# A change to a kernel

A Trainium2 kernel in raw Bass. Each change is traced through the code before it is run; then its result is given, and at the end why.

## The kernel

This version passes the check below. Parts that the changes do not touch are left out, as marked.

~~~python
from contextlib import ExitStack
from itertools import accumulate
import concourse.bass as bass
from concourse import mybir
F32 = mybir.dt.float32
BF16 = mybir.dt.bfloat16
F32R = mybir.dt.float32r
ALU = mybir.AluOpType
ACT = mybir.ActivationFunctionType
AX_X = mybir.AxisListType.X
P = 128
BANK = 512
EPS = 1e-5
HEADS = 16
class Chain:
    def __init__(self, engine, sem, done=0):
        self.engine, self.sem, self.done = engine, sem, done
    def __call__(self, instruction):
        self.done = self.done + 1
        instruction.then_inc(self.sem, 1)
        self.engine.wait_ge(self.sem, self.done)
def attention_and_butterfly_ffn(nc, x, w_qkv, b_qk_columns, b_v, w_exp, b_exp, up_planes, up_bias_columns, down_planes,
                                w_con_t, b_con, down_bias, out):
    B, N, D = x.shape
    HD = D // HEADS
    KD = D // P
    TILES = B * N // P
    CT = BANK // P
    CHUNKS = TILES // CT
    HID = w_exp.shape[1]
    HT = HID // P
    STAGES = up_planes.shape[0]
    PAIRS = HID // 2
    QB = 2048
    SUPER = B * N * HEADS // QB
    QG = QB // BANK
    QT = QB // P
    KT = N // P
    PARTS = 2
    ROWS = 3 * HD
    VW = 32
    MAX_PARTS = 2
    HALF_N = N // 2
    HALF_P = P // 2
    UNITS = KT // 2
    EXPS = QG * KT
    PIECES = N // BANK
    TILES_ALL = SUPER * QT
    UNITS_ALL = SUPER * UNITS
    TURN_TILE = 1
    AHEAD = QT + 3
    COLUMNS = PIECES - 1
    PAIRS_OF_TILE = PIECES // 2
    PAIRED = QT + TURN_TILE
    WEIGHT_OPS = 36
    LOWEST = -3.4e38
    q_dram = nc.dram_tensor("q_parts", [PARTS, B * D, N], F32, kind="Internal").ap()
    k_dram = nc.dram_tensor("k_parts", [PARTS, B * D, N], F32, kind="Internal").ap()
    diff_dram = nc.dram_tensor("k_difference_parts", [PARTS, B * D, BANK], F32, kind="Internal").ap()
    v_dram = nc.dram_tensor("v_columns", [B * HEADS, P, KT, HD], F32, kind="Internal").ap()
    xnt_dram = nc.dram_tensor("xn_transposed", [P, KD, B * N], F32, kind="Internal").ap()
    x_tiles = x.rearrange("b (t p) d -> p (b t) d", p=P)
    out_tiles = out.rearrange("b (t p) d -> p (b t) d", p=P)
    with ExitStack() as ctx:
        before_ffn = ctx.enter_context(ExitStack())
        def sb(name, shape, dt=F32, until=ctx):
            return until.enter_context(nc.sbuf_tensor(name, shape, dt))
        def sem(name):
            return ctx.enter_context(nc.semaphore(name))
        psum = ctx.enter_context(nc.psum_tensor("psum", [P, 8, BANK], F32))
# ... lines 71 to 79 left out
        bias_up = sb("bias_up", [P, 2, HT])
        k_diff = [sb("k_diff0", [P, BANK], F32R, until=before_ffn)]
        prepare = ctx.enter_context(ExitStack())
        def row(vector, n=P):
            return vector.rearrange("(a d) -> a d", a=1).to_broadcast([n, vector.shape[0]])
        k_minus = sb("k_minus", [P, 2, BANK], F32R, until=prepare)
        wqkv = sb("wqkv", [P, KD, 3 * D], until=prepare)
        bqk = sb("bqk", [P, 2 * KD], until=prepare)
        bv = sb("bv", [P, D], until=prepare)
        btail = sb("btail", [P, 2, D], until=prepare)
        stats = sb("stats", [P, 2 * CT, 6], until=prepare)
        mv = sb("mv", [P, 2 * CT, 2], until=prepare)
        std = sb("std", [P, 2, CT], until=prepare)
        rstd = sb("rstd", [P, 2, CT], until=prepare)
        eps = sb("eps", [P, 1], until=prepare)
        wait_slot = sb("wait_slot", [P, 1], until=prepare)
        xn = sb("xn", [P, 2 * CT, D], until=prepare)
        xnt = sb("xnt", [P, 2 * KD, BANK], until=prepare)
        v_sb = sb("v_sb", [P, 2 * HEADS, CT * HD], until=prepare)
        parts = sb("parts", [P, 2 * KD * PARTS, BANK], F32R, until=prepare)
        k_kept = sb("k_kept", [P, KD, BANK], until=prepare)
        diff_parts = sb("diff_parts", [P, KD * PARTS, BANK], F32R, until=prepare)
        s_q = [sem(f"q_rows_loaded{n}") for n in range(4)]
        s_k = [sem(f"k_rows_loaded{n}") for n in range(2)]
        LOADS, K_LOADS = 6, 9
        def load_q(sp, head, half, slot, halves=(0, 1)):
            rows = bass.ds(HD * head, HD)
            for lower in (HALF_P * n for n in halves):
                for first, part in enumerate((0, 0, 1)):
                    src = q_dram[part, rows, QB * half:QB * half + QB]
                    dst = q_rows[slot][lower + HD * first:lower + HD * first + HD, :].bitcast(F32)
                    sp.dma_start(dst, src).then_inc(s_q[slot], 16)
        def load_k(sp, head, slot, halves=(0, 1), difference=True):
            rows = bass.ds(HD * head, HD)
            for half in halves:
                for first, part in enumerate((0, 1, 0)):
                    src = k_dram[part, rows, HALF_N * half:HALF_N * half + HALF_N]
                    lower = HALF_P * half + HD * first
                    sp.dma_start(k_rows[slot][lower:lower + HD, :].bitcast(F32), src).then_inc(s_k[slot], 16)
            for first, part in enumerate((0, 1, 0)) if difference else ():
                lower = HALF_P + HD * first
                sp.dma_start(k_diff[slot][lower:lower + HD, :].bitcast(F32), diff_dram[part, rows, :]).then_inc(s_k[slot], 16)
        ps_xt, ps_qk, ps_v = psum[:, 0:2, :], psum[:, 2:6, :], psum[:, 6:8, :]
        s_w = sem("weights_loaded")
        s_minus = sem("minus_k_made")
        s_ident = sem("ident_made")
        s_x = [sem(f"x_loaded{n}") for n in range(2)]
        s_moments = sem("moments_done")
        s_std = sem("std_done")
        s_rstd = sem("rstd_done")
        s_xn = sem("xn_done")
        s_res = sem("residual_bias_added")
        s_xt_ps = sem("xt_transposed")
        s_xt = sem("xt_copied")
        s_qk_ps = sem("qk_multiplied")
        s_high = sem("high_part_done")
        s_parts = sem("parts_done")
# ... lines 137 to 141 left out
        s_v_ps = sem("v_multiplied")
        s_v = sem("v_done")
        s_parts_out = [sem(f"parts_stored{n}") for n in range(2 * KD)]
        s_v_out = [sem(f"v_stored{n}") for n in range(2)]
        s_xt_out = [sem(f"xt_stored{n}") for n in range(2)]
        def from_chunk(m):
            return ps_qk[:, m, :].rearrange("p (k t) -> p k t", t=QT) if m < KD else ps_qk[:, m, :]
        def in_chunk_order(m, dst):
            return dst.rearrange("p (t k) -> p k t", t=QT) if m < KD else dst
        def chunk_loop(step):
            for c in range(CHUNKS):
                step(c, c // 2, c % 2, min(c, 2), CHUNKS - c)
        IN_ROW = CHUNKS // B
        DIFF_FROM, DIFF_TO = IN_ROW - 2, IN_ROW - 1
        with nc.Block() as block:
            @block.gpsimd
            def _(pool):
                nc.gpsimd.memset(ident[:, :], 0.0).then_inc(s_ident, 1)
                nc.gpsimd.memset(ident_bf[:, :], 0.0).then_inc(s_ident, 1)
                nc.gpsimd.memset(one[:, :], 1.0).then_inc(s_ident, 1)
                nc.gpsimd.memset(eps[:, :], EPS).then_inc(s_ident, 1)
                pool.wait_ge(s_ident, 4)
                for m in (ident, ident_bf):
                    nc.gpsimd.affine_select(out=m[:, :], in_=m[:, :], compare_op=ALU.not_equal, fill=1.0,
                                            base=0, pattern=[[-1, P]], channel_multiplier=1).then_inc(s_ident, 1)
                pool.wait_ge(s_ident, 6)
                pool.wait_ge(s_w, 16 * 5)
                nc.gpsimd.tensor_tensor(btail[:, 0, :], btail[:, 0, :], btail[:, 1, :], ALU.add).then_inc(s_res, 1)
                pool.wait_ge(s_res, 1)
                tail_bias = btail[:, 0, :].unsqueeze(1).to_broadcast([P, CT, D])
                with pool.Fori(0, CHUNKS) as c:
                    pool.wait_ge(s_xn, CT * c + CT)
                    tiles = y[:, bass.ds(CT * c, CT), :]
                    nc.gpsimd.tensor_tensor(tiles, tiles, tail_bias, ALU.add).then_inc(s_res, 1)
            @block.sync
            def _(sp):
                sp.dma_start(y[:, 0:CT, :], x_tiles[:, 0:CT, :]).then_inc(s_x[0], 16)
                sp.dma_start(y[:, CT:2 * CT, :], x_tiles[:, CT:2 * CT, :]).then_inc(s_x[1], 16)
                sp.dma_start(wqkv[:, :, :], w_qkv.rearrange("(k p) n -> p k n", p=P)).then_inc(s_w, 16)
                sp.dma_start(bqk[:, :], b_qk_columns).then_inc(s_w, 16)
                sp.dma_start(bv[:, :], row(b_v)).then_inc(s_w, 16)
                sp.dma_start(btail[:, 0, :], row(b_con)).then_inc(s_w, 16)
                sp.dma_start(btail[:, 1, :], row(down_bias)).then_inc(s_w, 16)
                for c in range(2, 4):
                    sp.wait_ge(s_moments, 2 * CT * (c - 1))
                    sp.dma_start(y[:, CT * c:CT * c + CT, :], x_tiles[:, CT * c:CT * c + CT, :]).then_inc(s_x[c % 2], 16)
                def step(c, i, p, before, left):
                    if left > 4:
                        sp.wait_ge(s_moments, 2 * CT * (c + 3))
                        sp.dma_start(y[:, bass.ds(CT * c + 4 * CT, CT), :],
                                     x_tiles[:, bass.ds(CT * c + 4 * CT, CT), :]).then_inc(s_x[p], 16)
                    b, of_row = c // (CHUNKS // B), c % (CHUNKS // B)
                    sp.wait_ge(s_xt, KD * c + KD)
                    sp.dma_start(xnt_dram[:, :, bass.ds(BANK * c, BANK)], xnt[:, KD * p:KD * p + KD, :]).then_inc(s_xt_out[p], 16)
                    for m in range(2 * KD):
                        sp.wait_ge(s_parts, 2 * KD * c + m + 1)
                        rows = bass.ds(D * b + P * (m % KD), P)
                        dst = (q_dram if m < KD else k_dram)[:, rows, bass.ds(BANK * of_row, BANK)]
                        sp.dma_start(dst.rearrange("n r k -> r n k"), parts[:, PARTS * m:PARTS * m + PARTS, :].bitcast(F32))\
                          .then_inc(s_parts_out[m], 16)
                    if of_row == DIFF_TO:
                        for k in range(KD):
                            sp.wait_ge(s_diff_low, KD * b + k + 1)
                            rows = bass.ds(D * b + P * k, P)
                            sp.dma_start(diff_dram[:, rows, :].rearrange("n r k -> r n k"),
                                         diff_parts[:, PARTS * k:PARTS * k + PARTS, :].bitcast(F32)).then_inc(s_diff_out, 16)
                    sp.wait_ge(s_v, 2 * c + 2)
                    dst = v_dram[bass.ds(HEADS * b, HEADS), :, bass.ds(CT * of_row, CT), :].rearrange("h p t d -> p h (t d)")
                    sp.dma_start(dst, v_sb[:, HEADS * p:HEADS * p + HEADS, :]).then_inc(s_v_out[p], 16)
                    if c == IN_ROW + 1:
                        for m in range(2 * KD):
                            sp.wait_ge(s_parts_out[m], 16 * IN_ROW)
                        sp.wait_ge(s_diff_out, 16 * KD)
                    if c in (IN_ROW + 1, IN_ROW + 2):
                        load_k(sp, 0, 0, halves=(c - IN_ROW - 1,), difference=c == IN_ROW + 2)
                    if c in (IN_ROW + 3, IN_ROW + 4):
                        load_q(sp, 0, 0, 0, halves=(c - IN_ROW - 3,))
                chunk_loop(step)
            @block.scalar
            def _(act):
                def deviation(c, p):
                    act.wait_ge(s_moments, 2 * CT * c + 2 * CT)
                    nc.scalar.activation(std[:, p, :], mv[:, CT * p:CT * p + CT, 1], ACT.Sqrt, bias=eps[:, :]).then_inc(s_std, 1)
                act.wait_ge(s_ident, 6)
                nc.scalar.activation(warm[0:1, 0:1], one[0:1, 0:1], ACT.Sqrt)
                deviation(0, 0)
                deviation(1, 1)
                act.wait_ge(s_xt_ps, 1)
                for k in range(KD):
                    nc.scalar.copy(xnt[:, k, :], ps_xt[:, k, :]).then_inc(s_xt, 1)
                act.wait_ge(s_w, 16 * 5)
                def step(c, i, p, before, left):
                    def copy_next(q):
                        act.wait_ge(s_xt_ps, c + 2)
                        if before:
                            act.wait_ge(s_xt_out[q], 16 * (i + p))
                            act.wait_ge(s_v_ps, 2 * c)
                        for k in range(KD):
                            nc.scalar.copy(xnt[:, KD * q + k, :], ps_xt[:, k, :]).then_inc(s_xt, 1)
                    for m in range(2 * KD):
                        if m == KD and left > 1:
                            copy_next(1 - p)
                        act.wait_ge(s_qk_ps, 2 * KD * c + m + 1)
                        if before:
                            act.wait_ge(s_parts_out[m], 16 * c)
                        nc.scalar.activation(in_chunk_order(m, parts[:, PARTS * m, :]), from_chunk(m),
                                             ACT.Identity, bias=bqk[:, m:m + 1]).then_inc(s_high, 1)
                    if left > 2:
                        deviation(c + 2, p)
                    if left == 1:
                        act.wait_ge(s_k[0], 16 * K_LOADS)
                        for lower in (0, HALF_P):
                            keys = k_rows[0][lower:lower + ROWS, :].rearrange("p (c two k) -> p c two k", two=2, k=BANK)
                            nc.scalar.activation(k_minus[lower:lower + ROWS, :, :], keys[:, :, 1, :], ACT.Copy, scale=-1.0)\
                              .then_inc(s_minus, 1)
                    b, of_row = c // IN_ROW, c % IN_ROW
                    if of_row == DIFF_TO:
                        for k in range(KD):
                            act.wait_ge(s_diff, KD * b + k + 1)
                            if b > 0:
                                act.wait_ge(s_diff_out, 16 * KD * b)
                            nc.scalar.copy(diff_parts[:, PARTS * k, :], k_kept[:, k, :]).then_inc(s_diff_high, 1)
                chunk_loop(step)
            @block.vector
            def _(dve):
                def x_tile(c, t):
                    return y[:, bass.ds(CT * c + t, 1), :].rearrange("p o d -> p (o d)")
                def moments(c, i, p, again=True):
                    dve.wait_ge(s_x[p], 16 * i + 16)
                    if again:
                        dve.wait_ge(s_xn, CT * c - CT)
                    for t in range(CT):
                        nc.vector.bn_stats(stats[:, CT * p + t, :], x_tile(c, t)).then_inc(s_moments, 1)
                    dve.wait_ge(s_moments, 2 * CT * c + CT)
                    nc.vector.memset(wait_slot[:, :], 0.0)
                    for t in range(CT):
                        nc.vector.bn_aggr(mv[:, CT * p + t, :], stats[:, CT * p + t, :]).then_inc(s_moments, 1)
                def normalise(c, p, again=True):
                    dve.wait_ge(s_std, c + 1)
                    if again:
                        dve.wait_ge(s_xt_ps, c - 1)
                    nc.vector.reciprocal(rstd[:, p, :], std[:, p, :]).then_inc(s_rstd, 1)
                    dve.wait_ge(s_rstd, c + 1)
                    for t in range(CT):
                        nc.vector.tensor_scalar(xn[:, CT * p + t, :], x_tile(c, t), mv[:, CT * p + t, 0:1],
                                                rstd[:, p, t:t + 1], ALU.subtract, ALU.mult).then_inc(s_xn, 1)
                for c in range(2):
                    moments(c, 0, c, again=False)
                    normalise(c, c, again=False)
                dve.wait_ge(s_w, 16 * 5)
                bv_pair = bv[:, :].unsqueeze(1).to_broadcast([P, 2, D]).rearrange("p t (h d) -> p t h d", d=HD)
                def low_part(c, m):
                    dve.wait_ge(s_high, 2 * KD * c + m + 1)
                    high = in_chunk_order(m, parts[:, PARTS * m, :].bitcast(F32))
                    nc.vector.scalar_tensor_tensor(in_chunk_order(m, parts[:, PARTS * m + 1, :]), from_chunk(m),
                                                   bqk[:, m:m + 1], high, ALU.add, ALU.subtract).then_inc(s_parts, 1)
                def step(c, i, p, before, left):
                    if left > 2:
                        moments(c + 2, i + 1, p)
                    for m in range(KD):
                        low_part(c, m)
                    if left > 2:
                        normalise(c + 2, p)
                    b, of_row = c // IN_ROW, c % IN_ROW
                    for m in range(KD, 2 * KD):
                        k = m - KD
                        if of_row == DIFF_FROM:
                            dve.wait_ge(s_high, 2 * KD * c + m + 1)
                            nc.vector.tensor_copy(k_kept[:, k, :], ps_qk[:, m, :]).then_inc(s_kept, 1)
                        if of_row == DIFF_TO:
                            dve.wait_ge(s_high, 2 * KD * c + m + 1)
                            dve.wait_ge(s_kept, KD * b + k + 1)
                            nc.vector.tensor_tensor(k_kept[:, k, :], k_kept[:, k, :], ps_qk[:, m, :], ALU.subtract).then_inc(s_diff, 1)
                        low_part(c, m)
                    if of_row == DIFF_TO:
                        for k in range(KD):
                            dve.wait_ge(s_diff_high, KD * b + k + 1)
                            nc.vector.tensor_tensor(diff_parts[:, PARTS * k + 1, :], k_kept[:, k, :],
                                                    diff_parts[:, PARTS * k, :].bitcast(F32), ALU.subtract).then_inc(s_diff_low, 1)
                    if before > 1:
                        dve.wait_ge(s_v_out[p], 16 * i)
                    for t in range(2):
                        dve.wait_ge(s_v_ps, 2 * c + t + 1)
                        dst = v_sb[:, HEADS * p:HEADS * p + HEADS, 2 * HD * t:2 * HD * t + 2 * HD]
                        nc.vector.tensor_tensor(dst.rearrange("p h (t d) -> p t h d", d=HD),
                                                ps_v[:, t, :].rearrange("p (t h d) -> p t h d", t=2, d=HD), bv_pair, ALU.add)\
                          .then_inc(s_v, 1)
                chunk_loop(step)
            @block.tensor
            def _(pe):
                def transposes(c, p, first=False):
                    pe.wait_ge(s_xn, CT * c + CT)
                    if not first:
                        pe.wait_ge(s_xt, KD * c)
                    for k in range(KD):
                        for t in range(CT):
                            last = nc.tensor.transpose(ps_xt[:, k, P * t:P * t + P],
                                                       xn[:, CT * p + t, P * k:P * k + P], ident[:, :])
                    last.then_inc(s_xt_ps, 1)
                pe.wait_ge(s_ident, 6)
                transposes(0, 0, first=True)
                pe.wait_ge(s_w, 16 * 5)
                def step(c, i, p, before, left):
                    pe.wait_ge(s_xt, KD * c + KD)
                    if before:
                        pe.wait_ge(s_parts, 2 * KD * c)
                    for m in range(2 * KD):
                        if m == KD and left > 1:
                            transposes(c + 1, 1 - p)
                        for k in range(KD):
                            last = nc.tensor.matmul(ps_qk[:, m, :], wqkv[:, k, P * m:P * m + P],
                                                    xnt[:, KD * p + k, :], start=(k == 0), stop=(k == KD - 1))
                        last.then_inc(s_qk_ps, 1)
                    if before:
                        pe.wait_ge(s_v, 2 * c)
                    for t in range(CT):
                        for k in range(KD):
                            last = nc.tensor.matmul(ps_v[:, t // 2, (t % 2) * D:(t % 2) * D + D],
                                                    xnt[:, KD * p + k, P * t:P * t + P],
                                                    wqkv[:, k, 2 * D:3 * D], start=(k == 0), stop=(k == KD - 1))
                        if t % 2:
                            last.then_inc(s_v_ps, 1)
                chunk_loop(step)
        prepare.close()
        probs = sb("probs", [P, 4, QG * BANK], until=before_ffn)
        planes = sb("planes", [P, 2, 4, PAIRS], until=before_ffn)
        fold = sb("fold", [P, 3, PAIRS], until=before_ffn)
        v_cols = sb("v_cols", [P, 2 * KT, VW], until=before_ffn)
        q_rows += [sb("q_rows3", [P, QB], F32R, until=before_ffn)]
        k_rows += [sb("k_rows1", [P, HALF_N], F32R, until=before_ffn)]
        k_diff += [sb("k_diff1", [P, BANK], F32R, until=before_ffn)]
        o_t = sb("o_t", [P, QT, VW], until=before_ffn)
        maxima = sb("maxima", [P, 2, QT * COLUMNS], until=before_ffn)
        neg_max = sb("neg_max", [P, QT], until=before_ffn)
        neg_parts = sb("neg_parts", [P, MAX_PARTS * QT], BF16, until=before_ffn)
        neg_rows = sb("neg_rows", [MAX_PARTS * QT, P], F32R, until=before_ffn)
        recip = sb("recip", [P, QT], until=before_ffn)
        spill = sb("spill", [P, 2, BANK], until=before_ffn)
        merged = sb("merged", [P, BANK], BF16, until=before_ffn)
# ... lines 381 to 383 left out
        PIECE = [(1, 0), (1, 1), (0, 0), (1, 2), (0, 1), (0, 2), (1, 3), (0, 3)]
        DIFFERENCE, MERGED = 3, 6
        SCORE = [(r // 2 % 2, 2 * (r // 4) + r % 2) for r in range(2 * QG)]
        LAST_OF_HALF = [max(r for r in range(2 * QG) if SCORE[r][0] == h) for h in range(2)]
# ... lines 388 to 396 left out
        PAIR = [(1, 0), (0, 0), (1, 1), (0, 1)]
# ... lines 398 to 412 left out
        def region(n):
            return psum[:, bank_of[n], :]
        def spilled(n):
            return PAIRS_OF_TILE * PAIRED + n - PAIRED + 1
# ... lines 417 to 419 left out
        s_vc = [sem(f"v_cols_loaded{n}") for n in range(2)]
# ... lines 421 to 436 left out
        FIN = 3
# ... lines 438 to 447 left out
        LAST = UNITS_ALL - UNITS
        def turned_weights(m):
            return psum[:, 4 + m % 3, 0:D]
# ... lines 451 to 456 left out
        with nc.Block() as block:
            @block.gpsimd
            def _(pool):
# ... lines 460 to 477 left out
                def fold_weights(k):
# ... lines 479 to 486 left out
                    def tmp(q):
                        return fold[:, q, :].rearrange("p (n s) -> p n s", s=stride)
# ... lines 489 to 497 left out
                    if k % 6 == 1:
                        nc.gpsimd.tensor_tensor(tmp(1), b, plane(0, 1), mult).then_inc(s_fold, 1)
                        chain.done += 1
                    if k % 6 == 2:
# ... lines 502 to 508 left out
                def scale_and_add(s):
# ... lines 510 to 512 left out
                    dst = y[:, s:s + 1, :].rearrange("p o (t d) -> p (o t) d", d=HD)
                    nc.gpsimd.tensor_tensor(dst, dst, dims, ALU.add).then_inc(s_evac, 1)
                load_planes(0)
                for s in range(SUPER):
                    for k in range(WEIGHT_OPS * s, min(WEIGHT_OPS * s + WEIGHT_OPS, 6 * len(rows_of_turns))):
                        fold_weights(k)
                    scale_and_add(s)
                pool.wait_ge(s_evac, SUPER)
            @block.sync
            def _(sp):
                def load_v(n, slot):
                    src = v_dram[bass.ds(n, 1), :, :, :].rearrange("o p t d -> (o p) t d")
                    sp.dma_start(v_cols[:, KT * slot:KT * slot + KT, 0:HD], src).then_inc(s_vc[slot], 16)
                def place_neg(m):
                    sp.wait_ge(s_region_free, vector_uses[use_of["neg", m]])
                    for lower in (0, HALF_P):
                        dst = q_rows[m % 4][lower + ROWS:lower + ROWS + MAX_PARTS, :].bitcast(F32)
                        sp.dma_start(dst, neg_rows[:, :].bitcast(F32)).then_inc(s_neg_in, 16)
                wait_for_stores(sp)
                load_q(sp, 0, 1, 1)
                sp.wait_ge(s_ones, 1)
                for slot in range(2):
                    for lower in (0, HALF_P):
                        dst = k_rows[slot][lower + ROWS:lower + ROWS + MAX_PARTS, :].bitcast(F32)
                        sp.dma_start(dst, probs[0:MAX_PARTS, 2, :]).then_inc(s_ones_in, 16)
                sp.wait_ge(s_set, 2)
                load_v(0, 0)
                place_neg(0)
                for s in range(SUPER):
                    head, more = s // 2 + 1, s + 2 < SUPER
                    if s > 0:
                        sp.wait_ge(s_exp, EXPS * s)
                    if more:
                        load_q(sp, head, s % 2, (s + 2) % 4)
                    if more and s % 2 == 0:
                        load_k(sp, head, head % 2)
                        if s > 0:
                            sp.wait_ge(s_pv, KT * s)
                        load_v(head, head % 2)
                    if s + 1 < SUPER:
                        place_neg(s + 1)
                sp.dma_start(bias_up[:, 0, :], up_bias_columns).then_inc(s_bup, 16)
                sp.wait_ge(s_neg_in, 2 * 16 * SUPER)
                sp.wait_ge(s_ones_in, 16 * 4)
                for n in range(4):
                    sp.wait_ge(s_q[n], 16 * LOADS * SUPER // 4)
                for n in range(2):
                    sp.wait_ge(s_k[n], 16 * K_LOADS * SUPER // 4)
                    sp.wait_ge(s_vc[n], 16 * SUPER // 4)
            @block.scalar
            def _(act):
                def exp(u, r):
                    half, g = SCORE[r]
                    if g == 0 and u >= 2:
                        act.wait_ge(s_pv, 2 * (u - 2) + half + 1)
                    act.wait_ge(s_score, 2 * QG * u + r + 1)
                    nc.scalar.activation(probs[:, 2 * (u % 2) + half, BANK * g:BANK * g + BANK],
                                         ps_s[:, r % 4, :], ACT.Exp).then_inc(s_exp, 1)
                def rectify_pair(n, i):
                    nth = PAIRS_OF_TILE * n + i
                    act.wait_ge(s_diff_ps, nth + 1)
                    if nth >= QG:
                        act.wait_ge(s_region_free, vector_uses[use_of[(nth - QG) // PAIRS_OF_TILE, "second",
                                                                      (nth - QG) % PAIRS_OF_TILE]])
                    nc.scalar.activation(probs[:, 1, BANK * (nth % QG):BANK * (nth % QG) + BANK],
                                         region(use_of[n, "apart", i]), ACT.Relu).then_inc(s_spilled, 1)
                def rectify(n):
                    act.wait_ge(s_diff_ps, spilled(n))
                    if n >= PAIRED + 2:
                        act.wait_ge(s_region_free, vector_uses[use_of[n - 2, MERGED]])
                    nc.scalar.activation(spill[:, n % 2, :], region(use_of[n, DIFFERENCE]), ACT.Relu).then_inc(s_spilled, 1)
                for n in range(PAIRED):
# ... lines 585 to 636 left out
                def low_part(m):
                    dve.wait_ge(s_fin, FIN * m + 2)
                    nc.vector.tensor_tensor(neg_parts[:, QT:2 * QT], neg_max[:, :], neg_parts[:, 0:QT],
                                            ALU.subtract).then_inc(s_fin, 1)
# ... lines 641 to 704 left out
            def _(pe):
# ... lines 706 to 745 left out
                def neg_to_rows(m):
# ... lines 747 to 749 left out
                    turned = region(use)[0:MAX_PARTS * QT, 0:P // 2].bitcast(BF16)
                    nc.tensor.transpose(turned, neg_parts[:, :], ident_bf[:, :]).then_inc(s_region, 1)
                def score(u, r):
                    if u >= UNITS_ALL:
# ... lines 754 to 761 left out
                    nc.tensor.matmul(ps_s[:, r % 4, :], k_rows[s // 2 % 2][lower:lower + ROWS + MAX_PARTS, key:key + P],
                                     q_rows[s % 4][lower:lower + ROWS + MAX_PARTS, BANK * g:BANK * g + BANK],
                                     start=True, stop=True).then_inc(s_score, 1)
                def sums(u, half):
                    s, at = divmod(u, UNITS)
                    head = s // 2
                    if at == 0 and half == 0:
                        if s > 0:
                            pe.wait_ge(s_o_free, s)
                        pe.wait_ge(s_vc[head % 2], 16 * (head // 2 + 1))
                    pe.wait_ge(s_exp, 2 * QG * u + LAST_OF_HALF[half] + 1)
                    for g in range(QG):
                        last = nc.tensor.matmul(ps_o[VW * g:VW * g + VW, :], v_cols[:, KT * (head % 2) + UNITS * half + at, :],
                                                probs[:, 2 * (u % 2) + half, BANK * g:BANK * g + BANK],
                                                start=(at == 0 and half == 0), stop=(at == UNITS - 1 and half == 1))
                    last.then_inc(s_pv, 1)
                pe.wait_ge(s_k[0], 16 * K_LOADS)
                pe.wait_ge(s_minus, 2)
# ... lines 780 to 782 left out
                def turn_weights(m):
                    if m == 0:
                        pe.wait_ge(s_evac, SUPER - 2)
                        pe.wait_ge(s_region_free, vector_uses[use_of["neg", SUPER - 1]])
                    if m >= 3:
                        pe.wait_ge(s_wt, m - 2)
                    for k in range(KD):
                        last = nc.tensor.transpose(turned_weights(m)[:, P * k:P * k + P], w_down_t[:, k, P * m:P * m + P], ident[:, :])
                    last.then_inc(s_wt_ps, 1)
                def turn_bias():
                    pe.wait_ge(s_wt, HT)
                    for n in range(HT):
                        last = nc.tensor.matmul(psum[:, 4, n:n + 1], w_up[0:1, 2, P * n:P * n + P], one[0:1, 0:1],
                                                start=True, stop=True)
                    last.then_inc(s_bias_ps, 1)
                piece(PAIRED - 1, DIFFERENCE)
                for n in range(PAIRED, AHEAD):
# ... lines 800 to 865 left out
            def _(sp):
                def load(c, p):
                    sp.dma_start(xnt2[:, KD * p:KD * p + KD, :], xnt_dram[:, :, bass.ds(BANK * c, BANK)]).then_inc(s_xnt2[p], 16)
                load(0, 0)
                load(1, 1)
                def step(c, p, more=True):
                    if more:
                        sp.wait_ge(s_xp, c + 1)
                        load(c + 2, p)
                    sp.wait_ge(s_d, c + 1)
                    tiles = bass.ds(CT * c, CT)
                    sp.dma_start(out_tiles[:, tiles, :], y[:, tiles, :]).then_inc(s_out, 16)
                with sp.Fori(0, CHUNKS // 2 - 1) as i:
                    for p in range(2):
                        step(2 * i + p, p)
                for p in range(2):
                    step(CHUNKS - 2 + p, p, more=False)
                sp.wait_ge(s_out, 16 * CHUNKS)
                for p in range(2):
                    sp.wait_ge(s_xnt2[p], 16 * CHUNKS // 2)
            @block.tensor
            def _(pe):
                pe.wait_ge(s_wt, HT)
                pe.wait_ge(s_wu, KD)
                def up(c, i, p, first):
                    pe.wait_ge(s_xp, c + 1)
                    for m in range(HT):
                        if m >= 4:
                            pe.wait_ge(s_h, HT * c + m - 3)
                        elif not first:
                            pe.wait_ge(s_h, HT * c)
                        passes = [(w, x, k) for k in range(KD)
                                  for w, x in ((w_up_high, xn_high), (w_up_low, xn_high), (w_up_high, xn_low))]
                        for n, (w, x, k) in enumerate(passes):
                            last = nc.tensor.matmul(ps_h[:, m % 4, :], w[:, k, P * m:P * m + P], x[:, KD * p + k, :],
                                                    start=(n == 0), stop=(n == len(passes) - 1))
                        last.then_inc(s_h_ps, 1)
                def down(c, p, first):
                    if not first:
                        pe.wait_ge(s_d, c)
                    for m in range(HT):
                        pe.wait_ge(s_h_low, HT * c + m + 1)
                        for t in range(CT):
                            for n, (h, w) in enumerate(((hidden_high, w_down_high), (hidden_low, w_down_high),
                                                        (hidden_high, w_down_low))):
                                last = nc.tensor.matmul(ps_d[:, t, 0:D], h[:, m, P * t:P * t + P], w[:, m, :],
                                                        start=(m == 0 and n == 0), stop=(m == HT - 1 and n == 2))
                    last.then_inc(s_d_ps, 1)
                def step(c, i, p, first):
                    up(c, i, p, first)
                    down(c, p, first)
                ffn_loop(pe, step)
            @block.scalar
            def _(act):
                nc.scalar.activation(warm[0:1, 1:2], one[0:1, 0:1], ACT.Gelu)
                act.wait_ge(s_bias, 1)
                def step(c, i, p, first):
                    for m in range(HT):
                        act.wait_ge(s_h_ps, HT * c + m + 1)
                        if not first or m >= 2:
                            act.wait_ge(s_h_low, HT * c + m - 1)
                        nc.scalar.activation(gelus[:, m % 2, :], ps_h[:, m % 4, :], ACT.Gelu,
                                             bias=bias_up[:, 1, m:m + 1]).then_inc(s_h, 1)
                        act.wait_ge(s_h, HT * c + m + 1)
                        nc.scalar.copy(hidden_high[:, m, :], gelus[:, m % 2, :]).then_inc(s_h_high, 1)
                ffn_loop(act, step)
            @block.vector
            def _(dve):
                def split_xn(c, i, p):
                    slot = slice(KD * p, KD * p + KD)
                    dve.wait_ge(s_xnt2[p], 16 * (i + 1))
                    nc.vector.tensor_copy(xn_high[:, slot, :], xnt2[:, slot, :]).then_inc(s_xp_high, 1)
                    dve.wait_ge(s_xp_high, c + 1)
                    nc.vector.tensor_tensor(xn_low[:, slot, :], xnt2[:, slot, :], xn_high[:, slot, :].bitcast(F32),
                                            ALU.subtract).then_inc(s_xp, 1)
                split_xn(0, 0, 0)
                def step(c, i, p, left):
                    for m in range(HT):
                        dve.wait_ge(s_h_high, HT * c + m + 1)
                        nc.vector.tensor_tensor(hidden_low[:, m, :], gelus[:, m % 2, :], hidden_high[:, m, :].bitcast(F32),
                                                ALU.subtract).then_inc(s_h_low, 1)
                    if left > 1:
                        split_xn(c + 1, i + p, 1 - p)
                    dve.wait_ge(s_d_ps, c + 1)
                    tiles = y[:, bass.ds(CT * c, CT), :]
                    nc.vector.tensor_tensor(tiles, ps_d[:, :, 0:D], tiles, ALU.add).then_inc(s_d, 1)
                with dve.Fori(0, CHUNKS // 2 - 1) as i:
                    for p in range(2):
                        step(2 * i + p, i, p, 2)
                for p in range(2):
                    step(CHUNKS - 2 + p, CHUNKS // 2 - 1, p, 2 - p)
def kernel(L0_attn_x, L0_attn_W_qkv, L0_attn_b_qkv, L0_ffn_W_exp, L0_ffn_b_exp, L0_ffn_up_weights, L0_ffn_up_bias,
# ... lines 958 to 961 left out
    def planes(weights):
        return np.ascontiguousarray(np.asarray(weights).transpose(0, 2, 3, 1))
    def columns(vector):
        return np.asarray(vector).reshape(-1, P).T
    D = L0_attn_x.shape[-1]
    data = {
        "x": np.asarray(L0_attn_x), "w_qkv": np.asarray(L0_attn_W_qkv), "b_qk_columns": columns(L0_attn_b_qkv[:2 * D]),
        "b_v": np.asarray(L0_attn_b_qkv[2 * D:]),
        "w_exp": np.asarray(L0_ffn_W_exp), "b_exp": np.asarray(L0_ffn_b_exp),
        "up_planes": planes(L0_ffn_up_weights), "up_bias_columns": columns(L0_ffn_up_bias),
        "down_planes": planes(L0_ffn_down_weights),
# ... lines 973 to 977 left out
    for name, a in data.items():
        a = np.ascontiguousarray(a)
        arrays[f"in_{name}"] = a
        args.append(nc.dram_tensor(f"in_{name}", a.shape, mybir.dt.from_np(a.dtype), kind="ExternalInput").ap())
    shape = data["x"].shape
    out = nc.dram_tensor("out", shape, F32, kind="ExternalOutput").ap()
# ... lines 984 to 987 left out
~~~

## The check

Each version is built for the chip and then run in the instruction-level simulator with its race detector on. The run must end, and the outputs must be finite and agree with the reference within bounds. A version can fail by a data race, a semaphore race, a deadlock, NaN or inf, wrong values, a read of memory that it has not written, or a refusal by the build. The simulator fills memory that was never written with NaN and refuses most reads of bytes that still belong to an earlier tile. The race detector takes semaphore waits and drains, with what follows from them, as order. Queue order serves between TensorE's matmuls and transposes, except in the row-tile case below; on another engine it does not order a compute instruction's write after an earlier compute instruction's read, whatever the distance. It also counts as data races, when nothing orders them, two engines on one PSUM bank and 32-partition quadrant, reads included; two matmuls from different row tiles of one tiling mode into one bank and quadrant; and two Pool instructions in which different Q7 cores both read or both write the same 16 partitions, the cores being counted from each operand's start partition. A wait on an engine's compute instruction covers its earlier compute instructions. Most reads of SBUF or PSUM bytes last written under another tensor's name are refused, padding included.

## Change 1, to the kernel above

~~~diff
--- before.py
+++ after.py
@@ -57,7 +57,7 @@
     q_dram = nc.dram_tensor("q_parts", [PARTS, B * D, N], F32, kind="Internal").ap()
     k_dram = nc.dram_tensor("k_parts", [PARTS, B * D, N], F32, kind="Internal").ap()
     diff_dram = nc.dram_tensor("k_difference_parts", [PARTS, B * D, BANK], F32, kind="Internal").ap()
-    v_dram = nc.dram_tensor("v_columns", [B * HEADS, P, KT, HD], F32, kind="Internal").ap()
+    v_dram = nc.dram_tensor("v_columns", [CHUNKS, P, CT, D], F32, kind="Internal").ap()
     xnt_dram = nc.dram_tensor("xn_transposed", [P, KD, B * N], F32, kind="Internal").ap()
     x_tiles = x.rearrange("b (t p) d -> p (b t) d", p=P)
     out_tiles = out.rearrange("b (t p) d -> p (b t) d", p=P)
@@ -83,7 +83,11 @@
         def row(vector, n=P):
             return vector.rearrange("(a d) -> a d", a=1).to_broadcast([n, vector.shape[0]])
         k_minus = sb("k_minus", [P, 2, BANK], F32R, until=prepare)
-        wqkv = sb("wqkv", [P, KD, 3 * D], until=prepare)
+        wqkv_high = sb("wqkv_high", [P, KD, 3 * D], F32R, until=prepare)
+        wqkv_low = sb("wqkv_low", [P, KD, 3 * D], F32R, until=prepare)
+        xt_high = sb("xt_high", [P, 2 * KD, BANK], F32R, until=prepare)
+        xt_low = sb("xt_low", [P, 2 * KD, BANK], F32R, until=prepare)
+        nbias = sb("nbias", [P, 2, CT], until=prepare)
         bqk = sb("bqk", [P, 2 * KD], until=prepare)
         bv = sb("bv", [P, D], until=prepare)
         btail = sb("btail", [P, 2, D], until=prepare)
@@ -95,7 +99,8 @@
         wait_slot = sb("wait_slot", [P, 1], until=prepare)
         xn = sb("xn", [P, 2 * CT, D], until=prepare)
         xnt = sb("xnt", [P, 2 * KD, BANK], until=prepare)
-        v_sb = sb("v_sb", [P, 2 * HEADS, CT * HD], until=prepare)
+        v_sb = sb("v_sb", [P, 2, CT, D], until=prepare)
+        wqkv = v_sb[:, :, :, :].rearrange("p a t d -> p (a t d)")[:, 0:KD * 3 * D].rearrange("p (k n) -> p k n", k=KD)
         parts = sb("parts", [P, 2 * KD * PARTS, BANK], F32R, until=prepare)
         k_kept = sb("k_kept", [P, KD, BANK], until=prepare)
         diff_parts = sb("diff_parts", [P, KD * PARTS, BANK], F32R, until=prepare)
@@ -127,6 +132,11 @@
         s_moments = sem("moments_done")
         s_std = sem("std_done")
         s_rstd = sem("rstd_done")
+        s_nbias = sem("minus_mean_scaled")
+        s_wq_high = sem("w_qkv_high_parts")
+        s_wq = sem("w_qkv_split")
+        s_xt_high = sem("xt_high_parts")
+        s_xt_low = sem("xt_split")
         s_xn = sem("xn_done")
         s_res = sem("residual_bias_added")
         s_xt_ps = sem("xt_transposed")
@@ -177,7 +187,7 @@
             def _(sp):
                 sp.dma_start(y[:, 0:CT, :], x_tiles[:, 0:CT, :]).then_inc(s_x[0], 16)
                 sp.dma_start(y[:, CT:2 * CT, :], x_tiles[:, CT:2 * CT, :]).then_inc(s_x[1], 16)
-                sp.dma_start(wqkv[:, :, :], w_qkv.rearrange("(k p) n -> p k n", p=P)).then_inc(s_w, 16)
+                sp.dma_start(wqkv, w_qkv.rearrange("(k p) n -> p k n", p=P)).then_inc(s_w, 16)
                 sp.dma_start(bqk[:, :], b_qk_columns).then_inc(s_w, 16)
                 sp.dma_start(bv[:, :], row(b_v)).then_inc(s_w, 16)
                 sp.dma_start(btail[:, 0, :], row(b_con)).then_inc(s_w, 16)
@@ -206,8 +216,7 @@
                             sp.dma_start(diff_dram[:, rows, :].rearrange("n r k -> r n k"),
                                          diff_parts[:, PARTS * k:PARTS * k + PARTS, :].bitcast(F32)).then_inc(s_diff_out, 16)
                     sp.wait_ge(s_v, 2 * c + 2)
-                    dst = v_dram[bass.ds(HEADS * b, HEADS), :, bass.ds(CT * of_row, CT), :].rearrange("h p t d -> p h (t d)")
-                    sp.dma_start(dst, v_sb[:, HEADS * p:HEADS * p + HEADS, :]).then_inc(s_v_out[p], 16)
+                    sp.dma_start(v_dram[c, :, :, :], v_sb[:, p, :, :]).then_inc(s_v_out[p], 16)
                     if c == IN_ROW + 1:
                         for m in range(2 * KD):
                             sp.wait_ge(s_parts_out[m], 16 * IN_ROW)
@@ -222,25 +231,36 @@
                 def deviation(c, p):
                     act.wait_ge(s_moments, 2 * CT * c + 2 * CT)
                     nc.scalar.activation(std[:, p, :], mv[:, CT * p:CT * p + CT, 1], ACT.Sqrt, bias=eps[:, :]).then_inc(s_std, 1)
+                def x_tile(c, t):
+                    return y[:, bass.ds(CT * c + t, 1), :].rearrange("p o d -> p (o d)")
+                def normalise(c, p):
+                    act.wait_ge(s_nbias, c + 1)
+                    if c > 1:
+                        act.wait_ge(s_xt_ps, c - 1)
+                    for t in range(CT):
+                        nc.scalar.activation(xn[:, CT * p + t, :], x_tile(c, t), ACT.Identity, bias=nbias[:, p, t:t + 1],
+                                             scale=rstd[:, p, t:t + 1]).then_inc(s_xn, 1)
+                def copy_turned(c, q):
+                    act.wait_ge(s_xt_ps, c + 1)
+                    if c > 1:
+                        act.wait_ge(s_v_ps, 2 * (c - 1))
+                        act.wait_ge(s_xt_out[q], 16 * (c // 2))
+                    for k in range(KD):
+                        nc.scalar.copy(xt_high[:, KD * q + k, :], ps_xt[:, k, :]).then_inc(s_xt_high, 1)
+                        nc.scalar.copy(xnt[:, KD * q + k, :], ps_xt[:, k, :]).then_inc(s_xt, 1)
                 act.wait_ge(s_ident, 6)
                 nc.scalar.activation(warm[0:1, 0:1], one[0:1, 0:1], ACT.Sqrt)
-                deviation(0, 0)
-                deviation(1, 1)
-                act.wait_ge(s_xt_ps, 1)
+                for c in range(2):
+                    deviation(c, c)
+                    normalise(c, c)
+                act.wait_ge(s_w, 16 * 5)
                 for k in range(KD):
-                    nc.scalar.copy(xnt[:, k, :], ps_xt[:, k, :]).then_inc(s_xt, 1)
-                act.wait_ge(s_w, 16 * 5)
+                    nc.scalar.copy(wqkv_high[:, k, :], wqkv[:, k, :]).then_inc(s_wq_high, 1)
+                copy_turned(0, 0)
                 def step(c, i, p, before, left):
-                    def copy_next(q):
-                        act.wait_ge(s_xt_ps, c + 2)
-                        if before:
-                            act.wait_ge(s_xt_out[q], 16 * (i + p))
-                            act.wait_ge(s_v_ps, 2 * c)
-                        for k in range(KD):
-                            nc.scalar.copy(xnt[:, KD * q + k, :], ps_xt[:, k, :]).then_inc(s_xt, 1)
                     for m in range(2 * KD):
                         if m == KD and left > 1:
-                            copy_next(1 - p)
+                            copy_turned(c + 1, 1 - p)
                         act.wait_ge(s_qk_ps, 2 * KD * c + m + 1)
                         if before:
                             act.wait_ge(s_parts_out[m], 16 * c)
@@ -248,6 +268,7 @@
                                              ACT.Identity, bias=bqk[:, m:m + 1]).then_inc(s_high, 1)
                     if left > 2:
                         deviation(c + 2, p)
+                        normalise(c + 2, p)
                     if left == 1:
                         act.wait_ge(s_k[0], 16 * K_LOADS)
                         for lower in (0, HALF_P):
@@ -276,20 +297,31 @@
                     nc.vector.memset(wait_slot[:, :], 0.0)
                     for t in range(CT):
                         nc.vector.bn_aggr(mv[:, CT * p + t, :], stats[:, CT * p + t, :]).then_inc(s_moments, 1)
-                def normalise(c, p, again=True):
+                def scale_mean(c, p):
                     dve.wait_ge(s_std, c + 1)
-                    if again:
-                        dve.wait_ge(s_xt_ps, c - 1)
+                    if c > 1:
+                        dve.wait_ge(s_xn, CT * (c - 1))
                     nc.vector.reciprocal(rstd[:, p, :], std[:, p, :]).then_inc(s_rstd, 1)
                     dve.wait_ge(s_rstd, c + 1)
-                    for t in range(CT):
-                        nc.vector.tensor_scalar(xn[:, CT * p + t, :], x_tile(c, t), mv[:, CT * p + t, 0:1],
-                                                rstd[:, p, t:t + 1], ALU.subtract, ALU.mult).then_inc(s_xn, 1)
+                    nc.vector.scalar_tensor_tensor(nbias[:, p, :], mv[:, CT * p:CT * p + CT, 0], -1.0, rstd[:, p, :],
+                                                   ALU.mult, ALU.mult).then_inc(s_nbias, 1)
+                def low_turned(c, q):
+                    if c > 1:
+                        dve.wait_ge(s_v_ps, 2 * (c - 1))
+                    for k in range(KD):
+                        dve.wait_ge(s_xt, KD * c + k + 1)
+                        nc.vector.tensor_tensor(xt_low[:, KD * q + k, :], ps_xt[:, k, :], xt_high[:, KD * q + k, :].bitcast(F32),
+                                                ALU.subtract).then_inc(s_xt_low, 1)
                 for c in range(2):
                     moments(c, 0, c, again=False)
-                    normalise(c, c, again=False)
+                    scale_mean(c, c)
                 dve.wait_ge(s_w, 16 * 5)
-                bv_pair = bv[:, :].unsqueeze(1).to_broadcast([P, 2, D]).rearrange("p t (h d) -> p t h d", d=HD)
+                for k in range(KD):
+                    dve.wait_ge(s_wq_high, k + 1)
+                    nc.vector.tensor_tensor(wqkv_low[:, k, :], wqkv[:, k, :], wqkv_high[:, k, :].bitcast(F32), ALU.subtract)\
+                      .then_inc(s_wq, 1)
+                low_turned(0, 0)
+                bv_pair = bv[:, :].unsqueeze(1).to_broadcast([P, 2, D])
                 def low_part(c, m):
                     dve.wait_ge(s_high, 2 * KD * c + m + 1)
                     high = in_chunk_order(m, parts[:, PARTS * m, :].bitcast(F32))
@@ -301,7 +333,9 @@
                     for m in range(KD):
                         low_part(c, m)
                     if left > 2:
-                        normalise(c + 2, p)
+                        scale_mean(c + 2, p)
+                    if left > 1:
+                        low_turned(c + 1, 1 - p)
                     b, of_row = c // IN_ROW, c % IN_ROW
                     for m in range(KD, 2 * KD):
                         k = m - KD
@@ -320,11 +354,12 @@
                                                     diff_parts[:, PARTS * k, :].bitcast(F32), ALU.subtract).then_inc(s_diff_low, 1)
                     if before > 1:
                         dve.wait_ge(s_v_out[p], 16 * i)
+                    if before == 0:
+                        dve.wait_ge(s_wq, KD)
                     for t in range(2):
                         dve.wait_ge(s_v_ps, 2 * c + t + 1)
-                        dst = v_sb[:, HEADS * p:HEADS * p + HEADS, 2 * HD * t:2 * HD * t + 2 * HD]
-                        nc.vector.tensor_tensor(dst.rearrange("p h (t d) -> p t h d", d=HD),
-                                                ps_v[:, t, :].rearrange("p (t h d) -> p t h d", t=2, d=HD), bv_pair, ALU.add)\
+                        nc.vector.tensor_tensor(v_sb[:, p, 2 * t:2 * t + 2, :], ps_v[:, t, :].rearrange("p (t d) -> p t d", t=2),
+                                                bv_pair, ALU.add)\
                           .then_inc(s_v, 1)
                 chunk_loop(step)
             @block.tensor
@@ -333,6 +368,7 @@
                     pe.wait_ge(s_xn, CT * c + CT)
                     if not first:
                         pe.wait_ge(s_xt, KD * c)
+                        pe.wait_ge(s_xt_low, KD * c)
                     for k in range(KD):
                         for t in range(CT):
                             last = nc.tensor.transpose(ps_xt[:, k, P * t:P * t + P],
@@ -340,30 +376,33 @@
                     last.then_inc(s_xt_ps, 1)
                 pe.wait_ge(s_ident, 6)
                 transposes(0, 0, first=True)
-                pe.wait_ge(s_w, 16 * 5)
+                pe.wait_ge(s_wq, KD)
                 def step(c, i, p, before, left):
-                    pe.wait_ge(s_xt, KD * c + KD)
+                    pe.wait_ge(s_xt_low, KD * c + KD)
                     if before:
                         pe.wait_ge(s_parts, 2 * KD * c)
+                    passes = [(w, x, k) for k in range(KD)
+                              for w, x in ((wqkv_high, xt_high), (wqkv_low, xt_high), (wqkv_high, xt_low))]
                     for m in range(2 * KD):
                         if m == KD and left > 1:
                             transposes(c + 1, 1 - p)
-                        for k in range(KD):
-                            last = nc.tensor.matmul(ps_qk[:, m, :], wqkv[:, k, P * m:P * m + P],
-                                                    xnt[:, KD * p + k, :], start=(k == 0), stop=(k == KD - 1))
+                        for n, (w, x, k) in enumerate(passes):
+                            last = nc.tensor.matmul(ps_qk[:, m, :], w[:, k, P * m:P * m + P], x[:, KD * p + k, :],
+                                                    start=(n == 0), stop=(n == len(passes) - 1))
                         last.then_inc(s_qk_ps, 1)
                     if before:
                         pe.wait_ge(s_v, 2 * c)
                     for t in range(CT):
-                        for k in range(KD):
+                        for n, (w, x, k) in enumerate(passes):
                             last = nc.tensor.matmul(ps_v[:, t // 2, (t % 2) * D:(t % 2) * D + D],
-                                                    xnt[:, KD * p + k, P * t:P * t + P],
-                                                    wqkv[:, k, 2 * D:3 * D], start=(k == 0), stop=(k == KD - 1))
+                                                    x[:, KD * p + k, P * t:P * t + P],
+                                                    w[:, k, 2 * D:3 * D], start=(n == 0), stop=(n == len(passes) - 1))
                         if t % 2:
                             last.then_inc(s_v_ps, 1)
                 chunk_loop(step)
         prepare.close()
         probs = sb("probs", [P, 4, QG * BANK], until=before_ffn)
+        maxima = sb("maxima", [P, 2, QT * COLUMNS], until=before_ffn)
         planes = sb("planes", [P, 2, 4, PAIRS], until=before_ffn)
         fold = sb("fold", [P, 3, PAIRS], until=before_ffn)
         v_cols = sb("v_cols", [P, 2 * KT, VW], until=before_ffn)
@@ -371,7 +410,6 @@
         k_rows += [sb("k_rows1", [P, HALF_N], F32R, until=before_ffn)]
         k_diff += [sb("k_diff1", [P, BANK], F32R, until=before_ffn)]
         o_t = sb("o_t", [P, QT, VW], until=before_ffn)
-        maxima = sb("maxima", [P, 2, QT * COLUMNS], until=before_ffn)
         neg_max = sb("neg_max", [P, QT], until=before_ffn)
         neg_parts = sb("neg_parts", [P, MAX_PARTS * QT], BF16, until=before_ffn)
         neg_rows = sb("neg_rows", [MAX_PARTS * QT, P], F32R, until=before_ffn)
@@ -521,8 +559,11 @@
             @block.sync
             def _(sp):
                 def load_v(n, slot):
-                    src = v_dram[bass.ds(n, 1), :, :, :].rearrange("o p t d -> (o p) t d")
-                    sp.dma_start(v_cols[:, KT * slot:KT * slot + KT, 0:HD], src).then_inc(s_vc[slot], 16)
+                    b, head = divmod(n, HEADS)
+                    for c in range(IN_ROW):
+                        src = v_dram[IN_ROW * b + c, :, :, HD * head:HD * head + HD]
+                        at = KT * slot + CT * c
+                        sp.dma_start(v_cols[:, at:at + CT, 0:HD], src).then_inc(s_vc[slot], 16)
                 def place_neg(m):
                     sp.wait_ge(s_region_free, vector_uses[use_of["neg", m]])
                     for lower in (0, HALF_P):
@@ -558,7 +599,7 @@
                     sp.wait_ge(s_q[n], 16 * LOADS * SUPER // 4)
                 for n in range(2):
                     sp.wait_ge(s_k[n], 16 * K_LOADS * SUPER // 4)
-                    sp.wait_ge(s_vc[n], 16 * SUPER // 4)
+                    sp.wait_ge(s_vc[n], 16 * IN_ROW * SUPER // 4)
             @block.scalar
             def _(act):
                 def exp(u, r):
@@ -768,7 +809,7 @@
                     if at == 0 and half == 0:
                         if s > 0:
                             pe.wait_ge(s_o_free, s)
-                        pe.wait_ge(s_vc[head % 2], 16 * (head // 2 + 1))
+                        pe.wait_ge(s_vc[head % 2], 16 * IN_ROW * (head // 2 + 1))
                     pe.wait_ge(s_exp, 2 * QG * u + LAST_OF_HALF[half] + 1)
                     for g in range(QG):
                         last = nc.tensor.matmul(ps_o[VW * g:VW * g + VW, :], v_cols[:, KT * (head % 2) + UNITS * half + at, :],
~~~

### Trace

1. The hunks in order.
   - `v_dram` becomes `[CHUNKS, P, CT, D]`.
   - New SBUF: `wqkv_high`, `wqkv_low`, `xt_high`, `xt_low`, `nbias`. `wqkv` becomes a view into `v_sb`, now `[P, 2, CT, D]`.
   - Five semaphores are added.
   - SP: the `wqkv` load and `v_dram` store change.
   - ACT: gains `normalise`, `copy_turned` and the weight copies.
   - DVE: loses normalising; gains `scale_mean`, `low_turned`, `wqkv_low` and a wait on `s_wq`.
   - PE: three-pass F32R matmuls, waiting on `s_xt_low` and `s_wq`.
   - `maxima` moves behind `probs`.
   - `load_v` makes IN_ROW DMAs, and the `s_vc` counts scale.

2. Sizes. `ps_xt` has 2 banks indexed by k and `ps_qk` has 4 indexed by 2*KD, so KD=2, D=256, HD=16, CT=4. Eight PIECE entries fit N=4096: IN_ROW=8, KT=32, QT=16.

3. Does the `wqkv` view fit, and who overwrites it? `v_sb` holds 2*4*256=2048 elements; the view takes 2*768=1536. Readers are the ACT copies (`s_wq_high`) and DVE subtractions (`s_wq`). The first V write is DVE at c=0, after `if before == 0: dve.wait_ge(s_wq, KD)`. The subtractions themselves waited for `s_wq_high` k+1, so ACT's reads are covered too. At c=1 the half p=1 is written later in DVE order, behind that wait. All bytes carry one tensor name, `v_sb`.

4. Normalising chain.
   - For c=0, `bn_stats` and `bn_aggr` bring `s_moments` to 8. ACT's `deviation(0)` raises `s_std` to 1. DVE's reciprocal and product raise `s_nbias` to 1. ACT writes `xn`, raising `s_xn` to 4.
   - Does DVE read `mv` too soon after writing it? The `s_std` wait passes through ACT's wait on `s_moments`, so no.
   - At c=2, `scale_mean` waits for `s_xn` 4*(2-1)=4, so chunk 0 no longer reads `rstd[0]` or `nbias[0]`.
   - `moments(2)` waits for the same 4, which implies `s_nbias` 1, so old readers of `stats` and `mv` are done.
   - `std[0]` is rewritten by `deviation(2)` after ACT itself waited for `s_nbias` 1.
   - `xn[0]` at c=2 waits for `s_xt_ps` 1, chunk 0's transposes.
   - Pool's add into `y` waits for `s_xn` CT*c+CT, now signalled by the last reader.

5. ACT operands: `bias=nbias[:, p, t:t + 1]` and `scale=rstd[:, p, t:t + 1]` are [P, 1] pointers; the Trainium skill allows both. x*rstd - mean*rstd is the required value.

6. PSUM `ps_xt`. ACT copies bank k twice, into `xt_high` and then `xnt`; only the second raises `s_xt`. DVE waits for `s_xt` KD*c+k+1, so ACT has left bank k and `xt_high` is written. ACT is then on the other bank, which the Trainium skill counts as safe. PE's next transposes wait for both `s_xt` and `s_xt_low` KD*c.

7. Reuse of `xt_high`, `xt_low`, `xnt`. At c=2 both engines wait for `s_v_ps` 2, which is chunk 0's last matmul group. At a middle c=9, 2*8=16 covers chunk 7, the last user of slot 1. The `xnt` store count is 16*(9//2)=64, the four stores of chunks 1, 3, 5, 7.

8. Can the engines lock up in step c? DVE handles m=0,1, then waits for `s_std` c+3. ACT reaches `deviation(c+2)` after all four high parts and `copy_turned(c+1)`. Those need PE's `transposes(c+1)`, whose `s_xn`, `s_xt` and `s_xt_low` counts date from step c-1 or the preamble. They also need `s_v_ps` 2*c, from PE step c-1. Moments of c+2 start DVE's step, so ACT proceeds. `normalise(c+2)` then needs `scale_mean(c+2)`, which is DVE's next work and itself needs only `s_xn` for chunk c. `low_turned(c+1)` follows ACT's copies. In the last step neither is called. Nothing circular appears.

9. PE groups. `passes` has 6 entries; start at n=0, stop at n=5. Both operands are F32R. The two V groups sharing a bank run one after the other in different columns, so clearing the bits for the second leaves the finished first intact.

10. V through DRAM. The store writes `v_dram[c]` as [P, 4, 256]; `load_v` reads columns HD*head of chunks IN_ROW*b+c into tiles CT*c to CT*c+3, the same token order. Each head adds 16*8=128; PE waits for 128*(head//2+1). A slot's next load follows `s_pv` KT*s, hence its previous consumption, so increments cannot mix. The final count 16*IN_ROW*SUPER//4 agrees.

11. Overlays after `prepare.close()`. New prepare offsets: `k_minus` 0, weights and xt parts 4096 to 32768, then small buffers; `xn` from about 36216, `xnt` 44408, `v_sb` 52600, `parts` 60792, `k_kept` 77176, `diff_parts` 81272 to 89464. Stores still in flight read `xnt`, `v_sb`, `parts` and `diff_parts`.
    - `maxima`, written from the first tile, now lies at 32768 to 33664, over `nbias`, `bqk` and part of `bv`, which no store reads. `probs` covers only `k_minus`, weights and xt parts, and `k_minus` stays beneath `probs[:, 0]` as before.
    - `planes`, `fold`, `v_cols` and the row buffers lay over stores, or follow `wait_for_stores(sp)`; its body is left out.
    - Could `neg_max`, `neg_parts` or `spill` fall on `diff_parts`? HID is not printed; with HID=1024 `neg_max` is at about 84864, so yes. `spill` and `merged` start with tile 17, whose scores need q slot 1, loaded after `wait_for_stores(sp)`. `neg_max` comes after 16 tiles; `negate` and its waits are left out, so that order stays unseen.

12. Space. With HID=1024 the second phase sums to about 90688 bytes and prepare to 89464, so the peak would not rise. The full total cannot be formed, since other tensors are left out.

13. Weighing. Every printed new access has a matching wait. The riskiest is V overwriting the raw weights in `v_sb`, closed by `dve.wait_ge(s_wq, KD)`. The remaining doubt is a race between late stores and small second-phase tensors such as `neg_max`, whose lines are hidden; moving `maxima` suits the new layout. Three-pass F32R products should hold accuracy. The forecast is a pass.

Verdict before the run: it passes the check (chance of passing: 77 in 100).

### Result

The version passed the check. It also gave the right result on a Trainium2 chip.

## Why change 1 passed

A near version read memory that it had not written, or went out of bounds:

~~~text
RuntimeError: Attempt to read data for sbuf tensor diff_parts (id: 39) accessed memory that's potentially conflicting with
  - maxima (line 67, 
~~~

From that version to this one:

~~~diff
--- before.py
+++ after.py
@@ -403,4 +403,5 @@
         prepare.close()
         probs = sb("probs", [P, 4, QG * BANK], until=before_ffn)
+        maxima = sb("maxima", [P, 2, QT * COLUMNS], until=before_ffn)
         planes = sb("planes", [P, 2, 4, PAIRS], until=before_ffn)
         fold = sb("fold", [P, 3, PAIRS], until=before_ffn)
@@ -410,5 +411,4 @@
         k_diff += [sb("k_diff1", [P, BANK], F32R, until=before_ffn)]
         o_t = sb("o_t", [P, QT, VW], until=before_ffn)
-        maxima = sb("maxima", [P, 2, QT * COLUMNS], until=before_ffn)
         neg_max = sb("neg_max", [P, QT], until=before_ffn)
         neg_parts = sb("neg_parts", [P, MAX_PARTS * QT], BF16, until=before_ffn)
~~~

The easiest place to break is memory reuse after `prepare.close()`. The new weight and `xt` parts, less the old `wqkv`, plus `nbias`, add 22560 bytes to the prepare group, moving `diff_parts` from 58712–66904 to 81272–89464 (declaration order, no padding). `diff_dram` stores may still be reading it then.

With `maxima` after `o_t`, its start depends on HID, which is not printed; HID=1024 gives 83968–84864, inside `diff_parts`. The near version's message names exactly that pair: a read of `diff_parts` against `maxima`. The reader is likely the late `diff_dram` store. Before the change `diff_parts` ended at 66904, below that `maxima`, which protected the passing kernel.

`maxima = sb("maxima", [P, 2, QT * COLUMNS], until=before_ffn)` straight after `probs` puts it at 32768–33664, over `nbias`, `bqk` and part of `bv`, which no store reads. gives the placement; the deciding rule is in the check: most reads of bytes last written under another tensor's name are refused. The other risk, V overwriting the raw weights in `v_sb`, is closed by `dve.wait_ge(s_wq, KD)`, with the ACT readers covered through `s_wq_high`.

The trace in hindsight. Step 11 decided it: it put `maxima` over buffers no store reads and `diff_parts` at 81272–89464; the recount agrees. Step 13 named the `v_sb` overwrite as riskiest, while the run shows the `maxima` placement as the one that failed; it mentioned that move only as one that "suits the new layout".

Step 11 assumed HID=1024 and left `negate`, `load_planes` and `wait_for_stores` unseen; step 12 shares the assumption. The pass settles the `neg_max` over `diff_parts` doubt for the checker, and the chip run gave right values.

To carry over. When a change enlarges a group of buffers that is freed and reused while stores may still read it, recompute the offsets and check that each early-written new tensor lies over bytes no pending store reads.
